# A change to a kernel

A Trainium2 kernel in raw Bass. Each change is traced through the code before it is run; then its result is given, and at the end why.

## The inputs

From the reference program:

~~~python
kernel_name = 'mk_adaln_attn_ffn_d1_seqx_r4_f1e08c'
~~~

The reference program's inputs, by name, type and shape:

~~~text
x: float32 [32, 64, 1024]
itok_B_0_15: int32 [32]
itok_B_0_7: int32 [32]
itok_B_2182_4065: int32 [32]
_lenS: int32 [32]
L0_cond_weights: float32 [16, 64, 64]
L0_attn_scales_q: float32 [8, 4096]
L0_attn_scales_k: float32 [8, 1024]
L0_attn_scales_v: float32 [8, 1024]
L0_attn_scales_o: float32 [32, 1024]
L0_attn_qw_q: int32 [1024, 4096]
L0_attn_qw_k: int32 [1024, 1024]
L0_attn_qw_v: int32 [1024, 1024]
L0_attn_qw_o: int32 [4096, 1024]
L0_cond2_W_sess: float32 [8, 64, 128]
L0_cond2_b_sess: float32 [8, 128]
L0_cond2_W2: float32 [128, 64]
L0_cond2_b2: float32 [64]
L0_ffn_W_base: float32 [1024, 1024]
L0_ffn_b_base: float32 [1024]
L0_ffn_W_router: float32 [8, 1024]
L0_ffn_A: float32 [8, 16, 1024]
L0_ffn_B: float32 [8, 1024, 16]
~~~

## The kernel

This version passes the check below. Parts that the changes do not touch are left out, as marked.

~~~python
import math
from contextlib import ExitStack
import concourse.bass as bass
from concourse import mybir
B, SEQ, H = 32, 64, 1024
TOK = B * SEQ
HD, NH, NKV = 128, 32, 8
REP = NH // NKV
HID, NEXP, RANK = 128, 8, 16
P = 128
KT = H // P
CH = 512
NC = TOK // CH
# ... lines 14 to 21 stand in the diff
ROPED = [u for u in UNITS if u != "v"]
WO_PIECES = 2 * REP
QKV_PIECES = 2 * NU
# ... lines 25 to 31 stand in the diff
P_UP = 2.0 ** 14
TINY = 2.0 ** -100
EXPONENT = 0x7F800000
# ... lines 35 to 37 left out
def build(nc, x, cond_rep, ids_rep, seq_rep, len_rep, cond_w, s_q, s_q_cols, s_k, s_v, s_o, q_q, q_k, q_v, q_o,
# ... lines 39 to 45 left out
    with ctx:
        def sb(name, shape, dt):
            return ctx.enter_context(nc.sbuf_tensor(name, shape, dt))
# ... lines 49 to 52 left out
        y = sb("y", [P, NT, H], f32)
        hid = sb("hid", [P, 2, KT, TOK], f16)
        QKV_END = 2 * KT * P * NU
        INT_END = QKV_END + KT * P * NI
        ACC_END = INT_END + 2 * CH * NI
        wts = sb("wts", [P, ACC_END + 2 * REP * H], f16)
        w_qkv = wts[:, 0:QKV_END].rearrange("p (u l k n) -> p u l k n", u=NU, l=2, k=KT)
        w_int = wts[:, QKV_END:INT_END].rearrange("p (u k n) -> p u k n", u=NI, k=KT)
        acc = wts[:, INT_END:ACC_END].bitcast(f32).rearrange("p (u n) -> p u n", u=NI)
        w_out = wts[:, ACC_END:].rearrange("p (h l n) -> p h l n", h=REP, l=2)
        int_stage = sb("int_stage", [P, CH], i32)
        int_raw = sb("int_raw", [P, NI * KT], f32)
        int_scale = sb("int_scale", [P, NI * KT], f32)
        work = sb("work", [P, 5632], f32)
# ... lines 67 to 71 left out
        qb = sb("qb", [P, 2, 2, CB, 2, SEQ], f16)
        kb = sb("kb", [P, 2, CH], f16)
        vb = sb("vb", [P, 2, CT, HD], f16)
        pp = sb("pp", [P, 2, CH], f16)
        pt = sb("pt", [P, 2, CT, P], f16)
        cb = sb("cb", [P, 2, REP, CH], f16)
        rmax = sb("rmax", [P, 2, CB], f32)
        rsum = sb("rsum", [P, 2, CB], f32)
        rinv = sb("rinv", [P, 2, CB], f32)
        cos_t = sb("cos_t", [P, SEQ], f32)
        sin_t = sb("sin_t", [P, SEQ], f32)
        mask_t = sb("mask_t", [P, SEQ], f32)
        id16 = sb("id16", [P, P], f16)
        small = sb("small", [P, 512], f32)
        misc = sb("misc", [P, 640], f32)
        stat = sb("stat", [P, 17 + WB_STATS], f32)
# ... lines 88 to 94 stand in the diff
        raw = hid[:, :, :, :].bitcast(f32).rearrange("p l k t -> p (l k t)")
        wc = cb[:, :, :, :].bitcast(f32).rearrange("p a h c -> p (a h c)").rearrange("p (i d) -> p i d", i=NT)
        tile_buf = [small[:, 0:CH], misc[:, 0:CH]]
        pj = [pb("pj0"), pb("pj1")]
        sa, sbk, ex = pb("sa"), pb("sbk"), pb("ex")
# ... lines 100 to 106 stand in the diff
                   stat_w stat_x stat_c2 stat_wb stat_x1 top_w top_x top_c2 top_wb top_x1
                   scal w_scales_ready h_scale_ready scales_ready
                   cond_done cond_hi cond_split
                   dq_scaled dq_hi w_ready int_in int_ready int_raw_in int_scaled kt_done kt_read added acc_read
                   proj_done proj_read rope_sum rope_hi qk_ready v_hi
                   scores_done masked rowmaxed shifted exps summed inverted probs probs_hi probs_split
                   tp_done pt_copied pv_done ctx_hi ctx_split o_done y_added wb_read
                   wsess_in masks_made wsess_masked onehot_made bias_done bias_ready c2_in small_split small_hi
                   h2_scale_ready wb_scale_ready x1_maxed hid_done gelu_done h2_hi h2_split src_done src_biased src_ready
# ... lines 116 to 118 left out
        S = {n: sem(n) for n in names.split()}
# ... lines 120 to 163 left out
        bias_t = small[:, 473:505]
# ... lines 165 to 174 left out
        def col(n, k=1):
            return sc[:, n:n + k]
        UNIT_SCALE = {u: col(S4 + {"k": 1, "v": 2}.get(u, 0)) for u in UNITS}
        def roped_index(j):
            return sum(1 for u in UNITS[:j] if u != "v")
        lg_bank = tp[:, :, :, :].bitcast(f32).rearrange("p l t n -> p (l t n)")
        base_bank = [cx[0], cx[1], sa, ex]
        gate_bank = [sbk, pj[0]]
        h_bank = [[cx[0], cx[1]], [pj[0], pj[1]]]
# ... lines 184 to 190 left out
        def w_out_piece(n, part):
            half, h = n // REP, n % REP
# ... lines 193 to 201 left out
        def tiles_at(t):
            return range(TILE_STARTS[t], TILE_STARTS[t + 1])
# ... lines 204 to 212 left out
        def load_cond(queue, i, odd, c):
            s = queue.value_load(cidx[0:1, ds(i * 2 + odd, 1)], min_val=0, max_val=15)
            queue.dma_start(wc[SEQ * odd:SEQ * (odd + 1), ds(i, 1), SEQ * odd:SEQ * (odd + 1)],
                            cond_w[ds(s, 1), :, :].rearrange("a c d -> c a d")).then_inc(wc_in[c], 16)
        @block.sync
        def _(sp):
# ... lines 219 to 224 left out
            sp.sem_inc(S["o_done"], YT)
            sp.sem_inc(S["y_added"], YT)
# ... lines 227 to 241 left out
            def load_piece(g, z):
                slot = z % 2
                if isinstance(g, int):
                    if PIECES * g + z >= 2:
                        sp.wait_ge(S["dq_scaled"], PIECES * g + z - 1)
                else:
                    sp.wait_ge(S["dq_scaled"], g * PIECES + (z - 1))
                if z < QKV_PIECES:
                    u, half = UNITS[z // 2], z % 2
                    qw, s = {"k": (q_k, s_k), "v": (q_v, s_v)}.get(u, (q_q, s_q))
                    col = g * HD if u in ("k", "v") else g * (REP * HD) + u * HD
# ... lines 253 to 258 left out
                else:
                    half, h = (z - QKV_PIECES) // REP, (z - QKV_PIECES) % REP
                    src = q_o[ds(g * (REP * HD) + h * HD, HD), half * 512:half * 512 + 512]
                    scale = s_o[ds(g * REP + h, 1), half * 512:half * 512 + 512].rearrange("a n -> (a n)").partition_broadcast(P)
                    sp.dma_start(stage[:, slot, 0, :].bitcast(i32), src).then_inc(staged[slot], 16)
                    sp.dma_start(stage[:, slot, 1, :], scale).then_inc(staged[slot], 16)
            def load_int(g, p):
                rows, at = 4 * P * (p % 2), g * (REP * HD) + (REP - NI + p // 2) * HD
                if not isinstance(g, int) or p:
                    sp.wait_ge(S["int_ready"], INT_PIECES * g + p)
                sp.dma_start(int_stage[:, :].rearrange("p (k n) -> p k n", k=4),
                             q_q[rows:rows + 4 * P, ds(at, HD)].rearrange("(k p) n -> p k n", p=P)).then_inc(S["int_in"], 16)
            def load_int_scales(g):
                at = g * HD
                if not isinstance(g, int):
# ... lines 274 to 277 left out
            for c in range(NC):
                with sp.Fori(CT * c, CT * (c + 1)) as i:
# ... lines 280 to 284 left out
                if c == 0:
# ... lines 286 to 288 left out
                    load_int(0, 0)
            for dst, src in ((cos_t, rope_cos), (sin_t, rope_sin), (mask_t, neg_mask), (id16, ident16)):
                sp.dma_start(dst[:, :], src).then_inc(S["consts_in"], 16)
            load_int(0, 1)
# ... lines 293 to 305 stand in the diff
                if k >= 2:
                    sp.wait_ge(S["wb_read"], k - 1)
                sp.dma_start(w32[:, k % 2, :], w_base_t[P * (k // 2):P * (k // 2 + 1), CH * (k % 2):CH * (k % 2 + 1)]).then_inc(wb_in[k % 2], 16)
            with sp.Fori(0, NT) as i:
                for odd in range(2):
                    s = sp.value_load(sidx[0:1, ds(i * 2 + odd, 1)], min_val=0, max_val=7)
                    sp.dma_start(ws[SEQ * odd:SEQ * (odd + 1), ds(i, 1), :],
                                 w_sess[ds(s, 1), :, :].rearrange("a c d -> c a d")).then_inc(S["wsess_in"], 16)
            sp.wait_ge(S["qk_ready"], len(ROPED) * NKV * NC)
            for dst, src in ((b2_t, b2.partition_broadcast(P)), (w2_t, w2), (bs_t, b_sess), (ids_t, ids_rep),
                             (len_t, len_rep), (seq_t, seq_rep), (row_t, row_of), (tt_t, t_of), (tri_t, tri),
                             (id32, ident32), (wr_t, w_router_t.rearrange("(k p) e -> p k e", p=P))):
                sp.dma_start(dst, src).then_inc(S["c2_in"], 16)
# ... lines 319 to 324 left out
            sp.wait_ge(S["probs_split"], 2 + 2 * NKV * NC)
            for z in range(WB_PIECES + A_PIECES):
                if z >= 2:
                    sp.wait_ge(S["wf_split"], z - 1)
                dst = wstage[:, z % 2, :]
                if z < A_PIECES:
                    dst = dst.rearrange("p (k n) -> p k n", k=4)
# ... lines 332 to 335 left out
                sp.dma_start(dst, src).then_inc(wf_in[z % 2], 16)
                if z == 1:
                    sp.wait_ge(S["o_done"], YT + YT * NKV * NC)
                    sp.dma_start(bc_t, b_cat).then_inc(S["bcat_in"], 16)
            sp.wait_ge(S["xf_split"], 2 * NT)
            for n in range(2):
                sp.dma_start(bb[n], b_base[512 * n:512 * (n + 1)].partition_broadcast(P)).then_inc(S["bb_in"], 16)
            for t in range(NT):
# ... lines 344 to 350 stand in the diff
            gp.memset(wc, 0.0).then_inc(S["wc_zero"], 1)
            def over_partitions(ready, count, lo, hi, done):
                gp.wait_ge(S[ready], count)
                gp.partition_all_reduce(top[:, lo:hi], stat[:, lo:hi], P, MAX).then_inc(S[done], 1)
# ... lines 355 to 370 stand in the diff
            over_partitions("stat_x1", 1, T_X1, T_X1 + 1, "top_x1")
            for i in range(NT):
                for kh in range(2):
                    gp.wait_ge(S["src_biased"], 2 * i + kh + 1)
                    tmp = src_tmp[i % 2][kh].rearrange("p (k e s) -> p k e s", e=2, s=SEQ)
                    gp.tensor_tensor(tmp, tmp, tm_t[:, 4 * kh:4 * kh + 4, 2 * i:2 * i + 2].unsqueeze(3).broadcast_to([P, 4, 2, SEQ]),
                                     ALU.mult).then_inc(S["src_ready"], 1)
        @block.vector
        def _(dve):
# ... lines 380 to 384 left out
            def dequant_scale(g, z):
                slot = z % 2
                dve.wait_ge(staged[slot], 32 * (PIECES // 2) * g + 32 * (z // 2 + 1))
                if not isinstance(g, int) or PIECES * g + z >= 2:
                    dve.wait_ge(S["w_ready"], PIECES * g + (z - 1))
                dve.scalar_tensor_tensor(out=w32[:, slot, :], in0=stage[:, slot, 0, :].bitcast(i32), scalar=-8.0,
                                         in1=stage[:, slot, 1, :], op0=ALU.add, op1=ALU.mult).then_inc(S["dq_scaled"], 1)
            def piece_dst(z, part):
                if z < QKV_PIECES:
                    return w_qkv[:, z // 2, part, 4 * (z % 2):4 * (z % 2) + 4, :].rearrange("p k n -> p (k n)")
                return w_out_piece(z - QKV_PIECES, part)
            def dequant_split(g, z):
                scale = UNIT_SCALE[UNITS[z // 2]] if z < QKV_PIECES else col(S4 + 3)
                dve.wait_ge(S["dq_hi"], PIECES * g + z + 1)
                dve.scalar_tensor_tensor(out=piece_dst(z, 1), in0=w32[:, z % 2, :], scalar=scale,
                                         in1=piece_dst(z, 0), op0=ALU.mult, op1=ALU.subtract).then_inc(S["w_ready"], 1)
            def dequant(g, z):
                dequant_scale(g, z)
                dequant_scale(g, z + 1)
                dequant_split(g, z)
                dequant_split(g, z + 1)
            def absmax(to, src, axis=X):
                return dve.tensor_reduce(to, src, axis, ALU.max, apply_absolute_value=True)
            def pow2(scale, inverse, of, n, b, bits_up):
                link(dve.tensor_scalar_max(of, of, TINY))
                link(dve.tensor_single_scalar(bits[:, b:b + n], of.bitcast(i32), EXPONENT, ALU.bitwise_and))
                link(dve.tensor_scalar(col(scale, n).bitcast(i32), bits[:, b:b + n], -1.0, float((254 + bits_up) << 23), ALU.mult, ALU.add))
# ... lines 412 to 418 left out
            def scale_ints(g):
                dve.wait_ge(S["int_raw_in"], 16 * g + 16)
                if not isinstance(g, int):
                    dve.wait_ge(S["kt_read"], NKT * NC * g)
# ... lines 423 to 439 left out
            for c in range(NC):
                for k in range(KT):
# ... lines 442 to 446 left out
                    dve.scalar_tensor_tensor(out=hid[:, 1, k, t], in0=cond_bank(n)[:, :], scalar=col(SH + c),
                                             in1=hid[:, 0, k, t], op0=ALU.mult, op1=ALU.subtract).then_inc(S["cond_split"], 1)
# ... lines 449 to 452 left out
                for z in FIRST_PIECES[c]:
                    dequant(0, z)
            def score_factors():
                link(dve.tensor_scalar(col(A, NC), col(ISH, NC), 1.0 / QKV_DOWN, None, ALU.mult))
                link(dve.tensor_scalar(col(QS, NC), col(A, NC), col(IS4), None, ALU.mult))
                link(dve.tensor_scalar(col(KS, NC), col(A, NC), col(IS4 + 1), HD ** -0.5, ALU.mult, ALU.mult))
                link(dve.tensor_tensor(col(F_SCORE, NC), col(QS, NC), col(KS, NC), ALU.mult))
                link(dve.tensor_scalar(col(AV, NC), col(A, NC), col(IS4 + 2), None, ALU.mult))
                link(dve.tensor_scalar(col(F_OUT, NC), col(AV, NC), col(IS4 + 3), None, ALU.mult))
# ... lines 462 to 487 left out
            def mask_sessions():
                dve.wait_ge(S["masks_made"], 1)
                dve.wait_ge(S["wsess_in"], 16 * B)
# ... lines 491 to 498 left out
            def rope(p4, j):
                g, c = p4
                m = 5 * NC * g + (5 * c + roped_index(j))
                if j < NU:
                    bank, ready, count = unit_bank[j], "proj_done", NU * NC * g + (NU * c + j + 1)
                    read, read_count = "proj_read", count
                else:
                    bank, ready, count = acc[:, j - NU, :], "added", NADD * NC * g + (NADD * c + (KT - 1) * (j - NU + 1))
                    read, read_count = "acc_read", NI * NC * g + (NI * c + j - NU + 1)
                a = ra[:, roped_index(j) % 2, :].rearrange("p (b s) -> p b s", b=CB)
                b = rb[:, :].rearrange("p (b s) -> p b s", b=CB)
                src = bank[:, :].rearrange("p (b s) -> p b s", b=CB)
                dve.wait_ge(S[ready], count)
                if not isinstance(g, int) or m >= 2:
                    dve.wait_ge(S["qk_ready"], m - (1 if roped_index(j) else 0))
                dve.tensor_tensor(a, src, tables(cos_t, CB), ALU.mult)
                half = HD // 2
                if not isinstance(g, int) or m >= 1:
                    dve.wait_ge(S["rope_sum"], m)
                dve.tensor_tensor(b[0:half], src[half:HD], sin_t[half:HD, :].unsqueeze(1).broadcast_to([half, CB, SEQ]), ALU.mult)
                dve.tensor_tensor(b[half:HD], src[0:half], sin_t[0:half, :].unsqueeze(1).broadcast_to([half, CB, SEQ]),
                                  ALU.mult).then_inc(S[read], 1)
                dve.wait_ge(S[read], read_count)
                dve.tensor_tensor(a, a, b, ALU.add).then_inc(S["rope_sum"], 1)
            def rope_split(p4, j):
                g, c = p4
                m = 5 * NC * g + (5 * c + roped_index(j))
                a = ra[:, roped_index(j) % 2, :].rearrange("p (b s) -> p b s", b=CB)
                dve.wait_ge(S["rope_hi"], m + 1)
                dve.tensor_tensor(rope_write(j, 1), a, rope_write(j, 0), ALU.subtract).then_inc(S["qk_ready"], 1)
            def v_split(p4):
                g, c = p4
                dve.wait_ge(S["v_hi"], NC * g + (c + 1))
                dve.scalar_tensor_tensor(out=vb[:, 1, :, :].rearrange("p t d -> p (t d)"), in0=unit_bank[V_AT][:, :], scalar=QKV_DOWN,
                                         in1=vb[:, 0, :, :].rearrange("p t d -> p (t d)"), op0=ALU.mult,
                                         op1=ALU.subtract).then_inc(S["proj_read"], 1)
            def soft_mask(g, c, h):
                r = 2 * NC * g + (2 * c + h)
                dve.wait_ge(S["scores_done"], r + 1 + 2)
                dve.wait_ge(S["probs_split"], r + 1)
                dve.scalar_tensor_tensor(out=sm[:, h, :, :], in0=score_bank[h][:, :].rearrange("p (b s) -> p b s", b=CB),
                                         scalar=col(F_SCORE + c), in1=tables(mask_t, CB), op0=ALU.mult,
                                         op1=ALU.add).then_inc(S["masked"], 1)
            def soft_shift(g, c, h):
                r = 2 * NC * g + (2 * c + h)
                dve.wait_ge(S["masked"], r + 1)
                dve.reduce_max(rmax[:, h, :], sm[:, h, :, :], X).then_inc(S["rowmaxed"], 1)
                dve.wait_ge(S["rowmaxed"], r + 1)
                dve.tensor_tensor(sm[:, h, :, :], sm[:, h, :, :], rmax[:, h, :].unsqueeze(2).broadcast_to([P, CB, SEQ]),
                                  ALU.subtract).then_inc(S["shifted"], 1)
            def soft_norm(g, c, h):
                r = 2 * NC * g + (2 * c + h)
                dve.wait_ge(S["exps"], r + 1)
                dve.reduce_sum(rsum[:, h, :], sm[:, h, :, :], X).then_inc(S["summed"], 1)
                dve.wait_ge(S["summed"], r + 1)
                dve.reciprocal(rinv[:, h, :], rsum[:, h, :]).then_inc(S["inverted"], 1)
                dve.wait_ge(S["inverted"], r + 1)
                dve.scalar_tensor_tensor(out=sm[:, h, :, :], in0=sm[:, h, :, :], scalar=P_UP,
                                         in1=rinv[:, h, :].unsqueeze(2).broadcast_to([P, CB, SEQ]), op0=ALU.mult,
                                         op1=ALU.mult).then_inc(S["probs"], 1)
# ... lines 559 to 569 left out
            def ctx_lo(g, c, h):
                r = 2 * NC * g + (2 * c + h)
                for e in range(2):
                    dve.wait_ge(S["ctx_hi"], 4 * NC * g + (4 * c + 2 * h + e + 1))
                    last = dve.scalar_tensor_tensor(out=ctx_dst(h, e, 1), in0=ctx_src(e), scalar=1.0 / P_UP,
                                                    in1=ctx_dst(h, e, 0), op0=ALU.mult, op1=ALU.subtract)
                last.then_inc(S["ctx_split"], 1)
            def x1_max(c, t):
                dve.wait_ge(S["y_added"], YT * NC * (NKV - 1) + (YT * c + t + 1 + YT))
                i, half = out_tile(t)
                return absmax(x1max[:, YT * c + t:YT * c + t + 1], y[:, CT * c + i, 512 * half:512 * half + 512])
            def add_out(g, c, ahead, between, last=False):
                banks = early_bank if last and c == NC - 2 else out_bank
                for t in range(YT):
                    dve.wait_ge(S["o_done"], YT * NC * g + (YT * c + t + 1 + YT))
                    i, half = out_tile(t)
                    dst = y[:, CT * c + i, 512 * half:512 * half + 512]
                    dve.scalar_tensor_tensor(out=dst, in0=banks[t % len(banks)][:, :], scalar=col(F_OUT + c), in1=dst,
                                             op0=ALU.mult, op1=ALU.add).then_inc(S["y_added"], 1)
                    if last and t:
                        x1_max(c, t - 1)
                    if ahead and t in ROPE_AFTER:
                        rope(ahead, NU + ROPE_AFTER.index(t))
# ... lines 593 to 610 stand in the diff
                if ahead:
                    extra(0)
                pt_copy(g, c, 0)
                soft_norm(g, c, 1)
                if ahead:
                    rope_split(ahead, 0)
                prob_split(g, c, 1)
                if ahead:
                    rope(ahead, 1)
                pt_copy(g, c, 1)
# ... lines 621 to 637 stand in the diff
                    pass
                def wo_between(t):
                    if t < 2:
                        dequant(g, PIECES - REP + 2 * t)
                def nxt_between(t):
                    if t in NEXT_AT:
                        dequant(g + 1, 2 * NEXT_AT.index(t))
# ... lines 645 to 647 left out
                def wo_next(t):
                    if t in (3, 4):
                        dequant(g + 1, QKV_PIECES + 2 * (t - 3))
                def wb_stats(t):
                    for k in (2 * t, 2 * t + 1):
# ... lines 653 to 660 stand in the diff
                    elif t == 4:
                        small_scales()
                    elif t == 5:
                        small_operands()
                    elif t == 6:
                        mask_sessions()
                for c in range(NC):
                    ahead = (g, c + 1) if c + 1 < NC else (None if last else (g + 1, 0))
                    extra = scales if not last and c == 3 else nothing
                    if last:
                        between = (wo_between, wb_stats, soft_between, small_between)[c]
                    else:
                        between = (wo_between, nothing, nxt_between, wo_next)[c]
                    end = step(g, c, ahead, extra, between, last)
# ... lines 675 to 680 stand in the diff
                    rope_split((0, 0), j)
                if j < 3:
                    dequant(0, 4 + 2 * j)
# ... lines 684 to 696 stand in the diff
                                          op0=ALU.mult, op1=ALU.mult))
# ... lines 698 to 705 stand in the diff
                        dve.wait_ge(S["h2_hi"], 4 * i + 2 * e + th + 1)
                        t = slice(512 * th, 512 * th + 512)
                        dve.scalar_tensor_tensor(out=h2[i % 2][:, 1, e, t], in0=g32[:, e, t], scalar=col(SH2),
# ... lines 709 to 713 left out
            def source_bias(i):
                if i >= 2:
                    dve.wait_ge(S["xf_split"], 2 * (i - 1))
                for kh in range(2):
                    dve.wait_ge(S["src_done"], 2 * i + kh + 1)
                    dve.scalar_tensor_tensor(out=src_tmp[i % 2][kh].rearrange("p (m s) -> p m s", s=SEQ),
                                             in0=score_bank[kh][:, :].rearrange("p (m s) -> p m s", s=SEQ),
                                             scalar=col(F_SRC), in1=b2_t.unsqueeze(1).broadcast_to([P, 8, SEQ]),
                                             op0=ALU.mult, op1=ALU.add).then_inc(S["src_biased"], 1)
# ... lines 723 to 728 left out
            link(dve.tensor_tensor(mx, mx, stat[:, T_B2:T_B2 + 1], ALU.add))
# ... lines 730 to 765 left out
            step_of(dve.tensor_tensor(g4, g4, q4, ALU.add))
# ... lines 767 to 779 left out
            for n in range(2 * NT):
                dst = y[:, n // 2, 512 * (n % 2):512 * (n % 2) + 512]
                dve.wait_ge(S["base_done"], n + 1)
                dve.scalar_tensor_tensor(out=dst, in0=base_bank[n % 4][:, :], scalar=col(F_BASE), in1=dst,
                                         op0=ALU.mult, op1=ALU.add).then_inc(S["base_added"], 1)
                dve.wait_ge(S["base_added"], n + 1)
                dve.tensor_tensor(dst, dst, bb[n % 2], ALU.add).then_inc(S["result"], 1)
        @block.scalar
        def _(act):
            def piece_dst(z):
                if z < QKV_PIECES:
                    return w_qkv[:, z // 2, 0, 4 * (z % 2):4 * (z % 2) + 4, :].rearrange("p k n -> p (k n)")
                return w_out_piece(z - QKV_PIECES, 0)
            def dequant_hi(g, z):
                scale = UNIT_SCALE[UNITS[z // 2]] if z < QKV_PIECES else col(S4 + 3)
                act.wait_ge(S["dq_scaled"], PIECES * g + z + 1)
                act.activation(piece_dst(z), w32[:, z % 2, :], ACT.Copy, scale=scale).then_inc(S["dq_hi"], 1)
            act.wait_ge(S["idx_in"], 32)
            act.wait_ge(S["wc_zero"], 1)
            for c in range(ACT_CHUNKS):
                with act.Fori(CT * c, CT * (c + 1)) as i:
                    load_cond(act, i, 1, c)
            def int_piece(g, p):
                act.wait_ge(S["int_in"], 16 * INT_PIECES * g + 16 * (p + 1))
                act.activation(w_int[:, p // 2, 4 * (p % 2):4 * (p % 2) + 4, :].rearrange("p k n -> p (k n)"), int_stage[:, :],
                               ACT.Copy, bias=-8.0).then_inc(S["int_ready"], 1)
            for c in range(NC):
# ... lines 807 to 813 left out
                for z in FIRST_PIECES[c]:
                    dequant_hi(0, z)
                    dequant_hi(0, z + 1)
                if c in (0, NC - 1):
                    int_piece(0, int(c > 0))
            def rope_hi(p4, j):
                g, c = p4
                m = 5 * NC * g + (5 * c + roped_index(j))
                a = ra[:, roped_index(j) % 2, :].rearrange("p (b s) -> p b s", b=CB)
                u = UNITS[j]
                dst = kb[:, 0, :].rearrange("p (b s) -> p b s", b=CB) if u == "k" else qb[:, u // 2, 0, :, u % 2, :]
                act.wait_ge(S["rope_sum"], m + 1)
                act.wait_ge(S["scores_done"], 2 * NC * g + 2 * c + 2)
                act.activation(dst, a, ACT.Copy).then_inc(S["rope_hi"], 1)
            def v_hi(p4):
                g, c = p4
                act.wait_ge(S["proj_done"], NU * NC * g + (NU * c + V_AT + 1))
                act.wait_ge(S["pv_done"], 2 * NC * g + 2 * c + 2)
                act.activation(vb[:, 0, :, :].rearrange("p t d -> p (t d)"), unit_bank[V_AT][:, :], ACT.Copy,
                               scale=QKV_DOWN).then_inc(S["v_hi"], 1)
            def exps(g, c, h):
                act.wait_ge(S["shifted"], 2 * NC * g + (2 * c + h + 1))
                act.activation(sm[:, h, :, :], sm[:, h, :, :], ACT.Exp).then_inc(S["exps"], 1)
# ... lines 837 to 841 left out
            def ctx_hi(g, c, h):
                r = 2 * NC * g + (2 * c + h)
                act.wait_ge(S["pv_done"], r + 1 + 2)
                act.wait_ge(S["o_done"], YT * NC * g + YT * c + YT)
                for e in range(2):
                    act.activation(ctx_dst(h, e, 0), ctx_src(e), ACT.Copy, scale=1.0 / P_UP).then_inc(S["ctx_hi"], 1)
            def read_tile(p4, n):
                g, c = p4
                i, k = n // KT, n % KT
                first = isinstance(g, int) and g == c == 0
                a = (KT - 1) * i + k - 1
                if n == 0:
                    act.wait_ge(S["int_scaled"], g + 1)
                act.wait_ge(S["kt_done"], NKT * NC * g + (NKT * c + n + 1))
# ... lines 856 to 864 stand in the diff
            def step(g, c, ahead, extra, tail, last=False):
                if ahead or not last:
                    exps(g, c, 0)
                prob_hi(g, c, 0)
                exps(g, c, 1)
                if ahead:
                    rope_hi(ahead, 0)
                    extra(0)
                prob_hi(g, c, 1)
                if ahead:
                    rope_hi(ahead, 1)
# ... lines 876 to 900 stand in the diff
                    pass
                def pair(g, z):
                    dequant_hi(g, z)
                    dequant_hi(g, z + 1)
                def wo_tail(t):
                    if t == 0:
                        act.wait_ge(S["o_done"], YT * NC * g + YT)
                    if t < 2:
                        pair(g, PIECES - REP + 2 * t)
                def next_int(p):
                    act.wait_ge(S["kt_done"], NKT * NC * g + (NKT * (NC - 1) + KT * (p // 2 + 1)))
                    int_piece(g + 1, p)
                def nxt_tail(t):
                    if t in NEXT_AT:
                        j = NEXT_AT.index(t)
                        act.wait_ge(S["proj_done"], NU * NC * g + (NU * (NC - 1) + j + 1))
                        pair(g + 1, 2 * j)
                    if t == YT - 1:
                        next_int(0)
# ... lines 920 to 925 stand in the diff
                def small_tail(t):
                    if t == YT - 1:
                        act.wait_ge(S["scales_ready"], 1)
                        for dst, src, scale in small_parts():
                            act.activation(dst(0), src, ACT.Copy, scale=scale).then_inc(S["small_hi"], 1)
                for c in range(NC):
                    ahead = (g, c + 1) if c + 1 < NC else (None if last else (g + 1, 0))
                    if last:
                        step(g, c, ahead, nothing, (wo_tail, nothing, nothing, small_tail)[c], last)
# ... lines 935 to 960 stand in the diff
            def source_hi(i):
                for kh in range(2):
# ... lines 963 to 965 left out
            def copy_lora(c):
                act.wait_ge(S["lora_done"], CT * (c + 1))
                act.activation(hw[:, CH * c:CH * (c + 1)], ex[:, :], ACT.Copy).then_inc(S["lora_copied"], 1)
            for i in range(NT):
                tiles = [(e, th) for e in range(2) for th in range(2)]
                for n, (e, th) in enumerate(tiles):
                    act.wait_ge(S["hid_done"], 4 * i + n + 1)
                    if i:
                        act.wait_ge(S["h2_split"], 4 * (i - 1) + n + 1)
                    act.activation(g32[:, e, 512 * th:512 * th + 512], h_bank[e][th][:, :], ACT.Gelu,
# ... lines 976 to 981 stand in the diff
                                   ACT.Copy, scale=col(SH2)).then_inc(S["h2_hi"], 1)
                wf_hi(i)
# ... lines 984 to 996 left out
        def _(pe):
            mm = nc.tensor.matmul
            for c in range(NC):
                pe.wait_ge(x_in[c], 16)
                pe.wait_ge(wc_in[c], 16 * CB)
                for k in range(KT):
                    n = c * KT + k
                    if n >= len(cond_banks):
                        pe.wait_ge(S["cond_split"], n - len(cond_banks) + 1)
# ... lines 1006 to 1009 left out
            PARTS = ((0, 0), (0, 1), (1, 0))
            def project(p4, j):
# ... lines 1012 to 1020 stand in the diff
                        pe.wait_ge(S["kt_read"], NKT * NC * g + (NKT * c - j))
                bank = unit_bank[j]
                if UNITS[j] == "v":
                    for i in range(CT):
                        for k in range(KT):
                            for lw, lh in PARTS:
                                last = mm(bank[:, P * i:P * (i + 1)], hid[:, lw, k, CH * c + P * i:CH * c + P * (i + 1)],
                                          w_qkv[:, j, lh, k, :], start=(k == 0 and (lw, lh) == (0, 0)),
                                          stop=(k == KT - 1 and (lw, lh) == (1, 0)))
                else:
                    for k in range(KT):
                        for lw, lh in PARTS:
                            last = mm(bank[:, :], w_qkv[:, j, lw, k, :], hid[:, lh, k, CH * c:CH * (c + 1)],
                                      start=(k == 0 and (lw, lh) == (0, 0)), stop=(k == KT - 1 and (lw, lh) == (1, 0)))
                last.then_inc(S["proj_done"], 1)
            def project_tile(p4, n):
                g, c = p4
                i, k = n // KT, n % KT
                first = isinstance(g, int) and g == c == 0
                if k % 4 == 0:
                    pe.wait_ge(S["int_ready"], INT_PIECES * g + (2 * i + k // 4 + 1))
# ... lines 1042 to 1048 stand in the diff
                   stop=True).then_inc(S["kt_done"], 1)
            def scores(g, c, h, early=False):
                pe.wait_ge(S["qk_ready"], 5 * NC * g + (5 * c + (3, 5)[h]))
                pe.wait_ge(S["y_added"], YT * NC * g + YT * c + (0 if early else (YT - 1, YT)[h]))
                for b in range(CB):
                    for lq, lk in PARTS:
                        last = mm(score_bank[h][:, SEQ * b:SEQ * (b + 1)], qb[:, h, lq, b, :, :].rearrange("p h s -> p (h s)"),
                                  kb[:, lk, SEQ * b:SEQ * (b + 1)], start=(lq, lk) == (0, 0), stop=(lq, lk) == (1, 0))
                last.then_inc(S["scores_done"], 1)
# ... lines 1058 to 1065 left out
            def weigh_values(g, c, h):
                r = 2 * NC * g + (2 * c + h)
                pe.wait_ge(S["proj_read"], NU * NC * g + (NU * c + V_AT + 1))
# ... lines 1069 to 1078 left out
            def project_out(g, c, ahead, early=False):
                banks = early_bank if early else out_bank
                for t in range(YT):
# ... lines 1082 to 1087 stand in the diff
                            pe.wait_ge(S["masked"], 2 * NC * g + (2 * c + 2))
                    if t % CT == 0:
                        pe.wait_ge(S["w_ready"], PIECES * g + (QKV_PIECES + REP * (1 + t // CT)))
                    if t == 2 and ahead:
                        pe.wait_ge(S["proj_read"], NU * NC * g + NU * (c + 2))
                    if t == 0 or t >= len(banks):
                        pe.wait_ge(S["y_added"], YT * NC * g + (YT * c + YT + (t - len(banks) + 1 if t else -1)))
                    i, half = out_tile(t)
                    n0 = 512 * half
                    for h in range(REP):
                        if ahead and h == REP // 2:
                            for n in tiles_at(t)[2:]:
                                project_tile(ahead, n)
                        if t == 0 and h == REP // 2:
                            pe.wait_ge(S["ctx_split"], 2 * NC * g + (2 * c + 2 + 2))
                        for lc, lw in PARTS:
                            last = mm(banks[t % len(banks)][:, :], cb[:, lc, h, P * i:P * (i + 1)], w_out[:, h, lw, n0:n0 + 512],
                                      start=(h == 0 and (lc, lw) == (0, 0)), stop=(h == REP - 1 and (lc, lw) == (1, 0)))
                    last.then_inc(S["o_done"], 1)
            def step(g, c, ahead, early=False, scored=False):
                if not scored:
                    scores(g, c, 0)
                if ahead:
                    project(ahead, 0)
                scores(g, c, 1)
                if ahead:
                    project(ahead, 1)
                transpose_probs(g, c, 0)
                if ahead:
                    project(ahead, 2)
# ... lines 1118 to 1139 stand in the diff
                group(g)
            group(NKV - 1, last=True)
            pe.wait_ge(S["onehot_made"], 1)
            pe.wait_ge(S["y_added"], YT * NC * NKV + YT - 2)
            mm(ex[:, 0:B], bs_t, hot_t, start=True, stop=True).then_inc(S["bias_done"], 1)
            pe.wait_ge(S["wsess_masked"], 1)
            def hidden2(i):
                for e in range(2):
                    rows = slice(SEQ * e, SEQ * (e + 1))
                    if i == 0 and e == 1:
                        pe.wait_ge(S["y_added"], YT * NC * NKV + YT)
# ... lines 1151 to 1168 left out
            def route_and_lora(i):
# ... lines 1170 to 1181 left out
                for k in range(KT):
                    for la, lx in PARTS:
                        last = mm(ex[:, tokens], a16[:, la, k, :], xpart(c, lx)[:, k, tokens],
# ... lines 1185 to 1197 left out
            def base(n):
                c, i, n0 = n // YT, (n // 2) % CT, 512 * (n % 2)
# ... lines 1200 to 1222 left out
            for n in range(2 * NT):
                if n >= 4:
                    base(n)
                pe.wait_ge(S["lora_ready"], n // YT + 1)
# ... lines 1227 to 1272 left out
~~~

## The check

Each version is built for the chip and then run in the instruction-level simulator with its race detector on. The run must end, and the outputs must be finite and agree with the reference within bounds. A version can fail by a data race, a semaphore race, a deadlock, NaN or inf, wrong values, a read of memory that it has not written, or a refusal by the build. The simulator fills memory that was never written with NaN and refuses most reads of bytes that still belong to an earlier tile.

## Change 1, to the kernel above

~~~diff
--- before.py
+++ after.py
@@ -14,8 +14,8 @@
 CB = CH // SEQ
 CT = CH // P
 NT = TOK // P
-UNITS = ("k", 0, 1, "v", 2, 3)
-NU, NI = 4, 2
+UNITS = ("k", 0, "v", 1, 2, 3)
+NU, NI = 3, 3
 V_AT = UNITS.index("v")
 NKT = NI * KT
 NADD = NI * (KT - 1)
@@ -25,7 +25,7 @@
 PIECES = WO_PIECES + QKV_PIECES
 INT_PIECES = 2 * NI
 YT = 2 * CT
-TILE_STARTS = (2, 4, 7, 10, 12, 14, 16, 16, 16)
+TILE_STARTS = (4, 6, 9, 12, 15, 18, 21, 24, 24)
 W_BITS = 11
 H_BITS = 14
 QKV_DOWN = 2.0 ** -26
@@ -88,7 +88,7 @@
         top = sb("top", [P, 17], f32)
         wbmax = stat[:, 17:17 + WB_STATS]
         x1max = sb("x1max", [P, NC * YT], f32)
-        sc = sb("sc", [P, 80], f32)
+        sc = sb("sc", [P, 68], f32)
         bits = sb("bits", [P, 16], i32)
         cidx = sb("cidx", [1, B], i32)
         sidx = sb("sidx", [1, B], i32)
@@ -100,7 +100,7 @@
         tp = pb("tp", (P, 2, CT, P), f16)
         cx = [pb("cx0"), pb("cx1")]
         score_bank = [sbk, sa]
-        unit_bank = [pj[0], pj[1], pj[0], ex]
+        unit_bank = [pj[0], pj[1], ex]
         out_bank = [sbk, sa, ex]
         early_bank = [cx[0], cx[1], ex]
         names = """consts_in idx_in stats_in stats2_in wc_zero
@@ -293,13 +293,17 @@
             for z in range(2, PIECES):
                 load_piece(0, z)
                 if z in (5, 7):
-                    load_int(0, (z - 1) // 2)
+                    load_int(0, z - 3)
+                    load_int(0, z - 2)
             with sp.Fori(1, NKV) as g:
                 for z in range(PIECES):
                     if z == QKV_PIECES:
                         load_int_scales(g)
-                        for p in range(INT_PIECES):
+                        for p in range(INT_PIECES - 2):
                             load_int(g, p)
+                    if z == QKV_PIECES + 2:
+                        load_int(g, INT_PIECES - 2)
+                        load_int(g, INT_PIECES - 1)
                     load_piece(g, z)
             sp.wait_ge(S["w_ready"], PIECES * NKV)
             for k in range(WB_STATS):
@@ -344,7 +348,7 @@
                 sp.wait_ge(S["result"], 2 * (t + 1))
                 sp.dma_start(out[P * t:P * (t + 1), :], y[:, t, :]).then_inc(S["stored"], 16)
             sp.wait_ge(S["stored"], 16 * NT)
-        NEXT_AT = (0, 1, 2, 4)
+        NEXT_AT = (0, 1, 4)
         FIRST_PIECES = ((0,), (), (), (2,))
         @block.gpsimd
         def _(gp):
@@ -355,16 +359,16 @@
             over_partitions("stat_w", 1, T_CW, T_S4 + 4, "top_w")
             for c in range(NC):
                 over_partitions("stat_x", c + 1, T_X + c, T_X + c + 1, "top_x")
-            with gp.Fori(0, NC * NKV) as s:
-                for n in range(NKT):
+            with gp.Fori(0, NC * NKV // 2) as s:
+                for odd, n in ((odd, n) for odd in range(2) for n in range(NKT)):
                     i, k = n // KT, n % KT
                     if k == 0:
                         continue
                     a = (KT - 1) * i + k - 1
-                    gp.wait_ge(S["kt_read"], NKT * s + (n + 1))
+                    gp.wait_ge(S["kt_read"], 2 * NKT * s + (NKT * odd + n + 1))
                     if k > 1:
-                        gp.wait_ge(S["added"], NADD * s + a)
-                    gp.tensor_tensor(acc[:, i, :], acc[:, i, :], tile_buf[a % 2], ALU.add).then_inc(S["added"], 1)
+                        gp.wait_ge(S["added"], 2 * NADD * s + (NADD * odd + a))
+                    gp.tensor_tensor(acc[:, i, :], acc[:, i, :], tile_buf[(NADD * odd + a) % 2], ALU.add).then_inc(S["added"], 1)
             over_partitions("stat_wb", 1, T_WB, T_WB + 1, "top_wb")
             over_partitions("stat_c2", 1, T_A, T_W2 + 1, "top_c2")
             over_partitions("stat_c2", 1, T_WS, T_BS + 1, "top_c2")
@@ -593,18 +597,19 @@
                     if ahead and t - 1 in ROPE_AFTER:
                         rope_split(ahead, NU + int(t == YT - 1))
                     between(t)
+                if ahead:
+                    rope_split(ahead, NU + NI - 1)
                 if last:
                     return x1_max(c, YT - 1)
             dve.wait_ge(S["consts_in"], 64)
-            ROPE_AFTER = (3, 6)
+            ROPE_AFTER = (2, 5, 7)
             def step(g, c, ahead, extra, between, last=False):
                 if ahead or not last:
                     soft_mask(g, c, 0)
                     soft_shift(g, c, 0)
                 if ahead:
                     rope(ahead, 0)
-                if ahead or not last:
-                    soft_norm(g, c, 0)
+                soft_norm(g, c, 0)
                 soft_mask(g, c, 1)
                 prob_split(g, c, 0)
                 soft_shift(g, c, 1)
@@ -621,17 +626,10 @@
                 if ahead:
                     rope_split(ahead, 1)
                     extra(1)
-                    rope(ahead, 2)
                 ctx_lo(g, c, 0)
-                if ahead:
-                    rope_split(ahead, 2)
-                    extra(2)
                 ctx_lo(g, c, 1)
                 if ahead:
                     v_split(ahead)
-                if last and c == NC - 2:
-                    soft_mask(g, c + 1, 0)
-                    soft_shift(g, c + 1, 0)
                 return add_out(g, c, ahead, between, last)
             def group(g, last=False):
                 def nothing(j):
@@ -653,8 +651,9 @@
                         dve.wait_ge(wb_in[k % 2], 16 * (k // 2 + 1))
                         absmax(wbmax[:, k:k + 1], w32[:, k % 2, :]).then_inc(S["wb_read"], 1)
                 def soft_between(t):
-                    if t == 1:
-                        soft_norm(g, NC - 1, 0)
+                    if t == 6:
+                        soft_mask(g, NC - 1, 0)
+                        soft_shift(g, NC - 1, 0)
                 def small_between(t):
                     if t == 1:
                         small_stats()
@@ -675,6 +674,7 @@
                 return end
             for j in range(NU):
                 if j == V_AT:
+                    score_factors()
                     v_split((0, 0))
                 else:
                     rope((0, 0), j)
@@ -684,13 +684,13 @@
             for j in range(NU, NU + NI):
                 rope((0, 0), j)
                 rope_split((0, 0), j)
-            dequant(0, PIECES - REP - 2)
-            score_factors()
             with dve.Fori(0, NKV - 1) as g:
                 group(g)
             group(NKV - 1, last=True).then_inc(S["x1_maxed"], 1)
             dve.wait_ge(S["x1_maxed"], 1)
             dve.reduce_max(stat[:, T_X1:T_X1 + 1], x1max[:, :], X).then_inc(S["stat_x1"], 1)
+            dve.wait_ge(S["bias_done"], 1)
+            dve.tensor_copy(bias_t, ex[:, 0:B]).then_inc(S["bias_ready"], 1)
             dve.wait_ge(S["top_x1"], 1)
             m, mx = col(BOUND), col(BOUND_X)
             link(dve.scalar_tensor_tensor(out=m, in0=top[:, T_X1:T_X1 + 1], scalar=float(SEQ), in1=top[:, T_WS:T_WS + 1],
@@ -698,8 +698,6 @@
             link(dve.tensor_tensor(m, m, top[:, T_BS:T_BS + 1], ALU.add))
             pow2(SH2, ISH2, m, 1, 0, H_BITS).then_inc(S["h2_scale_ready"], 1)
             dve.wait_ge(S["h2_scale_ready"], 1)
-            dve.wait_ge(S["bias_done"], 1)
-            dve.tensor_copy(bias_t, ex[:, 0:B]).then_inc(S["bias_ready"], 1)
             def h2_lo(i):
                 for e in range(2):
                     for th in range(2):
@@ -856,9 +854,9 @@
                 if k == 0:
                     dst = acc[:, i, :]
                     if not first:
-                        act.wait_ge(S["acc_read"], NI * NC * g + (NI * c + i - 1))
+                        act.wait_ge(S["acc_read"], NI * NC * g + (NI * c + i + 1 - NI))
                 else:
-                    dst = tile_buf[a % 2]
+                    dst = tile_buf[(NADD * c + a) % 2]
                     if not first or a >= 2:
                         act.wait_ge(S["added"], NADD * NC * g + (NADD * c + a - 1))
                 act.activation(dst, tile_bank(n, first)[:, :], ACT.Copy, scale=int_scale[:, n:n + 1]).then_inc(S["kt_read"], 1)
@@ -876,25 +874,26 @@
                     extra(1)
                 ctx_hi(g, c, 0)
                 if ahead:
-                    rope_hi(ahead, 2)
                     extra(2)
-                    read_tile(ahead, 0)
-                    read_tile(ahead, 1)
+                    for n in range(TILE_STARTS[0]):
+                        read_tile(ahead, n)
                 ctx_hi(g, c, 1)
                 if ahead:
                     v_hi(ahead)
-                if last and c == NC - 2:
-                    exps(g, c + 1, 0)
                 for t in range(YT):
                     if ahead:
                         for n in tiles_at(t):
                             read_tile(ahead, n)
-                        if t == 4:
+                        if t == 3:
                             rope_hi(ahead, NU)
-                        if t == 7:
+                        if t == 6:
                             rope_hi(ahead, NU + 1)
                     if t:
                         tail(t - 1)
+                if last and c == NC - 2:
+                    exps(g, c + 1, 0)
+                if ahead:
+                    rope_hi(ahead, NU + 2)
                 tail(YT - 1)
             def group(g, last=False):
                 def nothing(j=0):
@@ -920,6 +919,8 @@
                 def ints(j):
                     next_int(j + 1)
                 def wo_next(t):
+                    if t in (0, 2):
+                        next_int(INT_PIECES - 2 + t // 2)
                     if t in (3, 4):
                         act.wait_ge(S["o_done"], YT * NC * g + (YT * (NC - 1) + YT + CT))
                         pair(g + 1, QKV_PIECES + 2 * (t - 3))
@@ -935,26 +936,26 @@
                     else:
                         step(g, c, ahead, ints if c == 3 else nothing, (wo_tail, nothing, nxt_tail, wo_next)[c])
             for j in range(NU):
+                for n in (KT * j, KT * j + 1):
+                    read_tile((0, 0), n)
                 if j == V_AT:
                     v_hi((0, 0))
                 else:
                     rope_hi((0, 0), j)
-                for n in range(4 * j, 4 * j + 4):
+                for n in range(KT * j + 2, KT * (j + 1)):
                     read_tile((0, 0), n)
                 if j < 3:
                     dequant_hi(0, 4 + 2 * j)
                     dequant_hi(0, 5 + 2 * j)
                 if j < 2:
-                    int_piece(0, 2 + j)
+                    int_piece(0, 2 + 2 * j)
+                    int_piece(0, 3 + 2 * j)
             for j in range(NU, NU + NI):
                 rope_hi((0, 0), j)
-            for z in (PIECES - REP - 2, PIECES - REP - 1):
-                dequant_hi(0, z)
             with act.Fori(0, NKV - 1) as g:
                 group(g)
             group(NKV - 1, last=True)
             act.wait_ge(S["bias_ready"], 1)
-            act.wait_ge(S["h2_scale_ready"], 1)
             def wf_hi(z):
                 act.wait_ge(wf_in[z % 2], 16 * (z // 2 + 1))
                 act.activation(wf_dst(z, 0), wstage[:, z % 2, :], ACT.Copy, scale=wf_scale(z)).then_inc(S["wf_hi"], 1)
@@ -976,6 +977,8 @@
                                    bias=bias_t[:, 2 * i + e:2 * i + e + 1]).then_inc(S["gelu_done"], 1)
                 if i >= 2:
                     act.wait_ge(S["src_done"], 2 * (i - 1))
+                if i == 0:
+                    act.wait_ge(S["h2_scale_ready"], 1)
                 for n, (e, th) in enumerate(tiles):
                     act.wait_ge(S["gelu_done"], 4 * i + n + 1)
                     act.activation(h2[i % 2][:, 0, e, 512 * th:512 * th + 512], g32[:, e, 512 * th:512 * th + 512],
@@ -1012,9 +1015,7 @@
                 g, c = p4
                 n = NU * NC * g + (NU * c + j)
                 pe.wait_ge(S["w_ready"], PIECES * g + 2 * (j + 1))
-                if j == 2:
-                    pe.wait_ge(S["proj_read"], NU * NC * g + (NU * c + 1))
-                elif not (isinstance(g, int) and g == c == 0):
+                if not (isinstance(g, int) and g == c == 0):
                     if j == V_AT:
                         pe.wait_ge(S["y_added"], YT * NC * g + YT * c)
                     else:
@@ -1042,7 +1043,7 @@
                 if n >= 2:
                     pe.wait_ge(S["kt_read"], NKT * NC * g + (NKT * c + n - 1))
                 elif not first:
-                    pe.wait_ge(S["proj_read"], NU * NC * g + (NU * c + 2 + n))
+                    pe.wait_ge(S["proj_read"], NU * NC * g + (NU * c + 2 - n))
                 bank = tile_bank(n, first)
                 mm(bank[:, :], w_int[:, i, k, :], hid[:, 0, k, CH * c:CH * (c + 1)], start=True, stop=False)
                 mm(bank[:, :], w_int[:, i, k, :], hid[:, 1, k, CH * c:CH * (c + 1)], start=False,
@@ -1082,6 +1083,8 @@
                     if ahead:
                         for n in tiles_at(t)[:2]:
                             project_tile(ahead, n)
+                    if t == 5 and early:
+                        scores(*ahead, 0, early=True)
                     if t == 0:
                         pe.wait_ge(S["ctx_split"], 2 * NC * g + (2 * c + 1 + 2 + int(early)))
                         if not early:
@@ -1118,22 +1121,21 @@
                 weigh_values(g, c, 0)
                 transpose_probs(g, c, 1)
                 if ahead:
-                    project(ahead, 3)
-                    project_tile(ahead, 0)
-                    project_tile(ahead, 1)
+                    for n in range(TILE_STARTS[0]):
+                        project_tile(ahead, n)
                 weigh_values(g, c, 1)
-                if early:
-                    scores(*ahead, 0, early=True)
                 project_out(g, c, ahead, early)
             def group(g, last=False):
                 for c in range(NC):
                     step(g, c, (g, c + 1) if c + 1 < NC else (None if last else (g + 1, 0)),
                          early=last and c == NC - 2, scored=last and c == NC - 1)
             pe.wait_ge(S["consts_in"], 64)
-            pe.wait_ge(S["cond_split"], NC * KT)
+            pe.wait_ge(S["cond_split"], NC * KT - 3)
             for j in range(NU):
                 project((0, 0), j)
-                for n in range(4 * j, 4 * j + 4):
+                if j == 0:
+                    pe.wait_ge(S["cond_split"], NC * KT)
+                for n in range(KT * j, KT * (j + 1)):
                     project_tile((0, 0), n)
             pe.wait_ge(S["proj_read"], NU)
             with pe.Fori(0, NKV - 1) as g:
~~~

### Trace

1. The hunks in order.
- UNITS, NU, NI: 3 staged units and 3 integer units. V_AT becomes 2, NKT 24, NADD 21, QKV_PIECES 6, PIECES 14, INT_PIECES 6.
- TILE_STARTS: tile schedule of the ahead step.
- `sc`: 80 to 68 columns.
- `unit_bank`: v moves to `ex`.
- SP: order of `load_int` pieces.
- NEXT_AT: three entries.
- GpSimd: the add loop covers two chunks per trip.
- DVE `add_out`, `step`: ROPE_AFTER (2, 5, 7), an extra final split, softmax order.
- DVE `soft_between`, prologue `score_factors`, position of `bias_t`.
- ACT: `acc_read` count, `tile_buf` parity, positions of `rope_hi`, prologue, `h2_scale_ready`.
- PE: projection waits, early scores at t == 5, prologue.

2. Space. w_qkv is 2·8·128·3 = 6144 f16 elements, w_int 3072, acc 3072: 12288 in all. Before it was 8192 + 2048 + 2048 = 12288, so `wts` is unchanged. `int_raw` and `int_scale` each gain 32 bytes and `sc` loses 48: net +16 bytes. The column map of `sc` is left out, so whether 68 columns suffice cannot be formed from the printed lines.

3. Piece counts. The prologue dequantizes 0 and 2 through FIRST_PIECES, then 4, 6, 8 through `dequant(0, 4 + 2 * j)`, each call covering two pieces: 0 to 9. `wo_between` does PIECES - REP = 10 and 12. The next group gets 0, 2, 4 from NEXT_AT, then 6 and 8 from `wo_next`. All 14 are covered once, and the removed `PIECES - REP - 2` call would now be piece 8, already done.

4. Integer loads. At z = 5 SP loads p = 2 and 3; at z = 7, p = 4 and 5. `load_int(0, 3)` waits int_ready >= 3, which ACT's `int_piece(0, 2)` supplies after dequant_hi 4 and 5. Pieces 4 and 5 were issued to `staged` before this wait, so no cycle arises. p = 5 waits for `int_piece(0, 4)`, after pieces 6 and 7, also already loaded. In the loop p = 0..3 stand before z = 6 and p = 4, 5 before z = 8, while ACT converts 0 to 3 in `nxt_tail` and `ints`, then 4 and 5 in `wo_next`. This closes for the printed lines.

5. GpSimd parity. NADD = 21 is odd, so the buffer for chunk c, add a is (21c + a) % 2. GpSimd uses `NADD * odd + a`; a trip covers 42 adds, even, and a group 84, even. ACT uses `NADD * c + a`; c and odd have the same parity. Both pick one buffer. ACT's wait for added >= total - 1 leaves the older of the two free. Closed.

6. Units and rope indices. `roped_index` gives k 0, q0 1, q1 2 (j = 3), q2 3 (j = 4), q3 4 (j = 5). `load_int` starts at head REP - NI = 1, matching q1, q2, q3. Five increments of `qk_ready` per chunk are expected. Scores h = 0 wait for 3 of them (k, q0, q1), h = 1 for 5.

7. Splits in `add_out`. Do three integer units each get their low half? The printed line, not altered by the diff, is `rope_split(ahead, NU + int(t == YT - 1))` under `if ahead and t - 1 in ROPE_AFTER`. YT = 8. With ROPE_AFTER = (2, 5, 7):
- t = 2: `rope(ahead, 3)`.
- t = 3: t - 1 = 2, split of NU + 0 = unit 3 (q1).
- t = 5: `rope(ahead, 4)`.
- t = 6: t - 1 = 5, and t == 7 is false, so the split is again of unit 3 (q1).
- t = 7: `rope(ahead, 5)`; t - 1 = 6 is not in the tuple, so no split.
- After the loop: `rope_split(ahead, NU + NI - 1)` = unit 5 (q3).

Under the old tuple (3, 6) the splits fell at t = 4 and 7, giving units 4 and 5 of the old numbering, both correct. Now q1 is split twice and q2 never in an ahead step. Its low half keeps the one from the prologue, where `for j in range(NU, NU + NI)` does split every unit.

8. Does the count hang? `qk_ready` still rises five times, since the duplicate increments too. The duplicate waits rope_hi >= m + 1 with the m of q1, already met. `rope(ahead, 5)` has index 4 and waits qk_ready >= 5c + 3, met. So nothing blocks; the run goes on with the wrong write.

9. Is the duplicate write ordered with the reader? Take g = 0, c = 0, ahead chunk 1. The split at t = 6 writes the low half of q1 through `rope_write(j, 1)`. The body of `rope_write` is left out, but its partner `rope_hi` writes `qb[:, u // 2, 0, :, u % 2, :]`, and `scores` reads part lq = 1 of `qb[:, 0, ...]` for q0 and q1.

PE's `scores(0, 1, 0)` waits qk_ready >= 5 + 3 = 8 and y_added >= 8·1 + 7 = 15. qk_ready reaches 8 at the split of t = 3. y_added begins at 8, and the t = 6 add makes it 15. On DVE that add, with `.then_inc(S["y_added"], 1)`, stands before the split of t = 6. The duplicate raises qk_ready to 9, which nothing in scores h = 0 awaits. PE may therefore read q1's low half while DVE writes it.

Does PE's own work order it? PE issues the t = 7 output group before those scores, but its wait on y_added, 8 + 7 - 3 + 1 = 13, is met at the t = 4 add. PE's later time in the queue is chance, not a semaphore. The Trainium skill's overview states that engines run in parallel and synchronize only through semaphores, so no edge joins the write and the read. This is a write against a read on the same SBUF bytes, although the value rewritten comes from an unchanged `ra[:, 0, :]`: rope of index 4, which reuses that slot, is at t = 7.

10. The values. For chunk 1, q2's high half is new (`rope_hi(ahead, NU + 1)` at t == 6) and its low half belongs to chunk 0. The product drops the real low part and adds a foreign one, an error near f16 rounding in one head of four. That may or may not exceed the bound; it comes after the race in any case.

11. Remaining places, briefly. The early scores at t == 5 go before PE's t = 5 o_done, and DVE's duplicate at t = 6 follows its wait for the t = 6 o_done, so that one case is ordered. `soft_between` at t = 6 waits scores_done issued at t = 5; no cycle. ACT's `exps(g, c + 1, 0)` follows `shifted`, and DVE's now unconditional `soft_norm` has its `exps`. `h2_scale_ready` moved later on ACT but precedes the first use of SH2.

12. Weighing. The sums, counts and parities close, and no hang shows up. The stale index in `rope_split(ahead, NU + int(t == YT - 1))` makes a surplus write of q1's low half at t = 6, unordered with the matmuls of `scores` h = 0 in every ordinary ahead step, first at chunk 1. With the race detector on, that is expected to be met before any output comparison. Wrong values from q2's stale low half are the second possibility.

Verdict before the run: it fails with a data race (chance of passing: 4 in 100).

### Result

The version failed with a data race.

~~~text
RaceCondition: Single-core race (core 0)
READ(qb) without proper synchronization with prior op WRITE(qb) which is DVE instruction #175, but this READ is only synchronized with DVE instructions through #174.
Prior Instruction I-1545 : DVE TensorTensor wait:S[rope_hi]>=R[DVE_tmp_1518] out=[dt.float16@qb_set+1088:[[4096, 128], [128, 8], [1, 64]]] in=[dt.float32@work_set+3072:[[5632, 128], [1, 512]], dt.float16@qb_set+64:[[4096, 128], [128, 8], [1, 64]]] op=AluOpType.subtract  update:S[qk_ready]++1
Current Instruction I-6290 :  PE Matmult out=[dt.float32@sbk_set:[[512, 128], [1, 64]]] in=[dt.float16@kb_set:[[1024, 128], [1, 64]], dt.float16@qb_set+1024:[[4096, 128], [1, 128]]] start_tensor_calc=False stop_tensor_calc=True tile_size=(128, 128) tile_position=(0, 0) 
~~~

## Trying a fix

Steps 7 and 9 found it. The write at qb+1088 is the low half of q1 (1024 for the part, 64 for the second head), repeated at t = 6. The PE read of 128 elements at qb+1024 into sbk is scores h = 0. DVE #175 is unawaited.

~~~diff
--- before.py
+++ after.py
@@ -596,5 +596,5 @@
                         rope(ahead, NU + ROPE_AFTER.index(t))
                     if ahead and t - 1 in ROPE_AFTER:
-                        rope_split(ahead, NU + int(t == YT - 1))
+                        rope_split(ahead, NU + ROPE_AFTER.index(t - 1))
                     between(t)
                 if ahead:
~~~

The splits become unit 3 at t = 3, unit 4 at t = 6 and unit 5 after the loop, so each low half is written once and scores h = 0 waits for all it reads. The t = 6 split now waits for `rope_hi(ahead, NU + 1)`, which needs only tiles that PE can issue by then. Five increments remain. Left-out waits or the 68 columns of `sc` could still hide a fault, but the printed counts close, so passing is likely. Chance of passing: 86 in 100.

The patched version passed the check.

The run confirms that the one-line patch removes the race and that no second fault shows in the simulator; the patched version was not run on a chip. It cures the fault: each integer unit is split once per ahead step, so q2's stale low half goes too. It adds no wait beyond the one that belongs to the unit now split, and gives up nothing of the change. The printed ACT lines already name the three units correctly.

## Why change 1 failed

The rule is that engines synchronize only through semaphores, which the overview of the Trainium skill states: a write and a read of the same bytes on two engines are ordered only by a chain of waits, direct or through other engines. Where the increments sit on compute instructions, as those of DVE and PE do here, either the reader waits for an increment at or after the write, or the writer waits for one at or after the read, as in the early case of step 11. An increment that nobody awaits in time covers nothing, even when the total per chunk is right.

What protected these lines before the change was the tuple (3, 6). Its two entries matched the two values of `int(t == YT - 1)`, so each integer unit was split once, before the count that its reader awaited.

On a chip the racing write would likely repeat the same bytes, since q1's `ra` slot and high half are unchanged then. The same line leaves q2's low half stale in ahead steps; whether that exceeds the bound was not run.

The trace in hindsight. The trace's verdict was right. Step 7 decided it by evaluating the old index under the new tuple, and step 9 supplied the missing order.

One slip: step 1 says "v moves to `ex`". Before the change v was index 3 and `unit_bank[3]` was already `ex`; only its index became 2.

Step 2 left the `sc` columns open and step 9 leaned on the left-out `rope_write`. The message settles the latter, and the patched version, which keeps 68 columns and passes, settles the former for the simulator.

To carry over. When a schedule tuple gains entries, evaluate every index expression keyed to it at each trip. A hard-wired two-way choice can repeat one unit and skip another while the semaphore total still comes out right.
